# A change to a kernel

A Trainium2 kernel in raw Bass. Each change is traced through the code before it is run; then its result is given, and at the end why.

## The inputs

From the reference program:

~~~python
kernel_name = 'mk_xattn_ffn_d1_seqx_r4_8a6e81'
~~~

The reference program's inputs, by name, type and shape:

~~~text
x: float32 [16, 256, 256]
ctx_768: float32 [16, 77, 192]
L0_xattn_Wq: float32 [256, 512]
L0_xattn_Wk: float32 [192, 512]
L0_xattn_Wv: float32 [192, 512]
L0_xattn_Wo: float32 [512, 256]
L0_xattn_bo: float32 [256]
L0_ffn_wqkv: float32 [2, 256, 1536]
L0_ffn_q_scale: float32 [2, 64]
L0_ffn_k_scale: float32 [2, 64]
L0_ffn_wo: float32 [2, 512, 256]
L0_ffn_ln_g: float32 [2, 256]
L0_ffn_ln_b: float32 [2, 256]
L0_ffn_w1: float32 [2, 256, 1364]
L0_ffn_b1: float32 [2, 1364]
L0_ffn_w2: float32 [2, 682, 256]
L0_ffn_b2: float32 [2, 256]
~~~

## The kernel

This version passes the check below. Parts that the changes do not touch are left out, as marked.

~~~python
from contextlib import ExitStack
import numpy as np
import concourse.bass as bass
from concourse import mybir
F32 = mybir.dt.float32
F32R = mybir.dt.float32r
BF16 = mybir.dt.bfloat16
ALU = mybir.AluOpType
ACT = mybir.ActivationFunctionType
AX = mybir.AxisListType
P = 128
SEQS, T, D = 16, 256, 256
NT = T // P
KC = D // P
HEADS, DH = 8, 64
INNER = HEADS * DH
IC = INNER // P
CTX, CD = 77, 192
LAYERS = 2
ITEMS = LAYERS * SEQS
HID = int(D * 4 * 2 / 3)
FC = -(-HID // P)
TAIL = HID - (FC - 1) * P
TAIL_G = 64
# ... lines 25 to 31 left out
UNITS = 6
# ... lines 33 to 35 left out
def rope_tables():
    half = np.arange(0, DH, 2, dtype=np.float32)
    freq = np.arange(T, dtype=np.float32)[:, None] * (1.0 / 10000.0 ** (half / DH))[None, :]
    base = (half + 0.4 * DH) / (1.4 * DH)
# ... lines 40 to 44 left out
    out = np.empty((2, T, 2, DH), np.float32)
# ... lines 46 to 48 left out
    return np.ascontiguousarray(out.reshape(2, NT, P, 2, DH).transpose(2, 0, 1, 3, 4))
def masks():
    i, j = np.arange(P)[:, None], np.arange(P)[None, :]
    before = np.where(j < i, MASKED, 0.0)
    own = np.where(j > i, MASKED, 0.0)
    return np.concatenate([before, own, before, own, own, own, own, own], 1).astype(np.float32)
def at(n, per, k):
    if isinstance(n, int):
        return n * per + k
    i, c = n
    return i * (2 * per) + (c * per + k)
def of_parity(n):
    return 16 * (n // 2 + 1) if isinstance(n, int) else n[0] * 16 + 16 * (n[1] // 2 + 1)
def plus(n, d):
    return n + d if isinstance(n, int) else (n[0], n[1] + d)
def index(n):
    return n if isinstance(n, int) else n[0] * 2 + n[1]
def later(n):
    return not (isinstance(n, int) and n == 0)
def build(nc, x, ctx_in, xwq, xwk, xwv, xwo, xbo, wqkv, qsc, ksc, wo, lng, lnb, w1, b1, w2, b2, rope, mask, ident, out):
    ctx = ExitStack()
    with ctx:
        def sb(name, shape, dt=F32, where=ctx):
            return where.enter_context(nc.sbuf_tensor(name, shape, dt))
# ... lines 73 to 76 left out
        pb = ctx.enter_context(nc.psum_tensor("pb", [P, 8, 512], F32))
        id_f = sb("id_f", [P, P])
        id_b = sb("id_b", [P, P], BF16)
        mask_b = sb("mask_b", [P, 2, 512], BF16)
        half_neg = sb("half_neg", [P, 2 * HEADS])
        eps_t = sb("eps_t", [P, NT])
        cos_t = sb("cos_t", [P, LAYERS, NT, 2, DH])
        sin_t = sb("sin_t", [P, LAYERS, NT, 2, DH])
        b2_t = sb("b2_t", [P, LAYERS, D])
        bo_t = sb("bo_t", [P, D])
        b1_t = sb("b1_t", [P, LAYERS, 2, FC])
        lng_t = sb("lng_t", [P, LAYERS, KC])
        lnb_t = sb("lnb_t", [P, LAYERS, KC])
# ... lines 90 to 100 left out
        rope_raw = sb("rope_raw", [P, 2, NT, 2, DH], where=X)
        sc_t = sb("sc_t", [P, LAYERS, 2, 2, DH], where=X)
# ... lines 103 to 133 left out
        L = ctx.enter_context(ExitStack())
        x_cur = sb("x_cur", [P, NT, D], where=L)
        x_res = sb("x_res", [P, NT, D], where=L)
        x_orig = sb("x_orig", [P, NT, D], where=L)
# ... lines 138 to 144 left out
        qk_t = sb("qk_t", [P, 2, IC, T], where=L)
        v_t = sb("v_t", [P, 2, NT, INNER], where=L)
        p_t = sb("p_t", [P, 3, 512], where=L)
        pt_t = sb("pt_t", [P, 2, 512], where=L)
        s_nm = sb("s_nm", [P, UNITS, 4], where=L)
        s_sum = sb("s_sum", [P, UNITS, 4], where=L)
        s_inv = sb("s_inv", [P, UNITS, 4], where=L)
# ... lines 152 to 154 left out
        x1b = sb("x1b", [P, NT, D], where=L)
# ... lines 156 to 163 left out
        gl = sb("gl", [P, 2, T], where=L)
# ... lines 165 to 191 left out
        cur_load, res_load, orig_load, shift, x2_store = [sem(n) for n in (
            "cur_load", "res_load", "orig_load", "shift", "x2_store")]
        pe_xt, act_xhi, dve_xlo = sem("pe_xt"), sem("act_xhi"), sem("dve_xlo")
        pe_qkv, act_sq, act_v = sem("pe_qkv"), sem("act_sq"), sem("act_v")
        dve_ss, dve_cl, dve_rope = sem("dve_ss"), sem("dve_cl"), sem("dve_rope")
# ... lines 197 to 199 left out
        pe_pt, act_pt, pe_av, act_ohi, dve_olo = sem("pe_pt"), sem("act_pt"), sem("pe_av"), sem("act_ohi"), sem("dve_olo")
        pe_wo, dve_x1, pool_x1b, pool_x1o = sem("pe_wo"), sem("dve_x1"), sem("pool_x1b"), sem("pool_x1o")
        dve_bst, dve_bmv, pool_eps, pool_rst, dve_h = [sem(n) for n in ("dve_bst", "dve_bmv", "pool_eps", "pool_rst", "dve_h")]
        pe_ht, act_h, dve_hhi, dve_hlo = sem("pe_ht"), sem("act_h"), sem("dve_hhi"), sem("dve_hlo")
        pe_w1, act_gelu, dve_hg, dve_hghi, pool_hglo = [sem(n) for n in ("pe_w1", "act_gelu", "dve_hg", "dve_hghi", "pool_hglo")]
# ... lines 205 to 218 left out
        def x_roles(g):
            whole = isinstance(g, int)
            a = None if whole and g >= SEQS else g
            b = None if whole and not 1 <= g <= SEQS else plus(g, -1)
            d = None if whole and g < 2 else plus(g, -2)
            return a, b, d, (g if whole else g[1]) % 2
        def l_iterations(eng, run, between):
            for layer in range(LAYERS):
                first = layer * SEQS
                between(first)
                run(first)
                between(first + 1)
                run(first + 1)
                between(first + 2)
                peeled = 2 if layer else 4
                for g in range(first + 2, first + peeled):
                    run(g)
                ends = first + SEQS - (2 if layer else 0)
                with eng.Fori((first + peeled) // 2, ends // 2) as i:
                    for u in range(2):
                        run((i, u), layer)
            for g in range(ITEMS - 2, ITEMS + 2):
                run(g)
        def l_roles(g):
            a = g if not isinstance(g, int) or g < ITEMS else None
            b = plus(g, -1) if not isinstance(g, int) or 1 <= g <= ITEMS else None
# ... lines 245 to 250 stand in the diff
            return n // SEQS if isinstance(n, int) else layer
        def seq_of(n, layer):
            return n % SEQS if isinstance(n, int) else n[0] * 2 + (n[1] - layer * SEQS)
        def shifted(t):
            whole = t[:]
            return bass.AP(tensor=whole.tensor, offset=whole.offset, ap=[list(whole.ap[0]), [T + 1, KC], [1, T]])
        block = ctx.enter_context(nc.Block())
        @block.sync
        def _(sp):
            nonlocal CONSTS
            sp.dma_start(id_f[:], ident).then_inc(const_in, 16)
            sp.dma_start(raw_a[:, 0:KC * INNER].rearrange("p (c n) -> p c n", c=KC),
                         xwq.rearrange("(c p) n -> p c n", p=P)).then_inc(raw_a_in, 16)
            sp.dma_start(raw_a[:, KC * INNER:KC * INNER + IC * D].rearrange("p (c n) -> p c n", c=IC),
                         xwo.rearrange("(c p) n -> p c n", p=P)).then_inc(raw_a_in, 16)
            def load_x(n):
                par = (n if isinstance(n, int) else n[1]) % 2
                sp.dma_start(x_in[:, par], one(x_rows, index(n))).then_inc(x_load[par], 16)
                sp.dma_start(c_in[0:CTX, par, 0:CD],
                             ctx_in[bass.ds(index(n), 1)].rearrange("o s d -> s (o d)")).then_inc(c_load[par], 16)
            sp.wait_ge(zero_made, 1)
            load_x(0)
# ... lines 273 to 280 left out
            for layer in range(LAYERS):
                consts.append((b2_t[:, layer], b2[layer].partition_broadcast(P)))
                consts.append((b1_t[:, layer], b1[layer]))
# ... lines 284 to 305 left out
            def run_x(g):
# ... lines 307 to 312 left out
                if not isinstance(g, int) or g < SEQS - 2:
# ... lines 314 to 316 left out
                    load_x(plus(a, 2))
# ... lines 318 to 338 left out
            def run_l(g, layer=None):
                a, b, c, par = l_roles(g)
                if c is not None:
# ... lines 342 to 347 left out
                    if layer_of(c, layer) == LAYERS - 1:
                        sp.dma_start(x_orig[:], one(x1_dram, seq_of(c, layer))).then_inc(orig_load, 16)
                if a is not None and not (isinstance(a, int) and a == ITEMS - 1):
                    sp.wait_ge(pe_xt, at(a, 1, 1))
                    sp.dma_start(x_cur[:], one(y_dram, seq_of(plus(a, 1), layer))).then_inc(cur_load, 16)
                if c is not None:
                    sp.wait_ge(dve_x2, at(c, 1, 1))
                    dst = out_rows if layer_of(c, layer) == LAYERS - 1 else y_dram
# ... lines 356 to 378 left out
        def _(pe):
            def bank(b):
                return pb[:, b]
# ... lines 382 to 399 left out
            def x_scores(b, par, u):
# ... lines 401 to 406 left out
                for k in range(4):
                    r = odd * DH
                    mm = pe.matmul(pb[:, 2 + u % 2, k * P:k * P + CTX], xq_t[r:r + DH, par, k, t * P:t * P + P],
                                   xk_t[r:r + DH, par, k, :], start=True, stop=True)
# ... lines 411 to 418 left out
            def x_values(b, par, u):
# ... lines 420 to 423 left out
                for k in range(4):
                    h = 2 * k + odd
                    r, col = odd * DH, (k % 2) * T + t * P
                    mm = pe.matmul(pb[r:r + DH, 6 + k // 2, col:col + P], x_v[0:CTX, par, h * DH:h * DH + DH],
# ... lines 428 to 460 left out
            def run_x(g):
# ... lines 462 to 490 left out
                if a is not None and not (isinstance(a, int) and a == SEQS - 1):
                    x_turn(plus(a, 1), 1 - par)
# ... lines 493 to 501 left out
            def project(a, t, part):
                b = QKV_BANK[t, part]
                if part < 2 and b < 4 and later(a):
                    pe.wait_ge(act_qkt, at(plus(a, -1), 4, b + 1))
                if part == 2 and b == 2 and later(a):
                    pe.wait_ge(act_qkt, at(plus(a, -1), 4, 3))
                cols = slice(part * INNER, part * INNER + INNER)
                mm = split_product(bank(b), [(xt_hi[:, c * T + t * P:c * T + t * P + P],
                                              xt_lo[:, c * T + t * P:c * T + t * P + P],
                                              wqkv_hi[:, c, cols], wqkv_lo[:, c, cols]) for c in range(KC)], (True,))
                mm.then_inc(pe_qkv, 1)
            def turn_h(c):
                pe.wait_ge(dve_h, at(c, 1, 1))
                for k in range(KC):
                    for t in range(NT):
                        mm = pe.transpose(pb[:, 7, k * T + t * P:k * T + t * P + P], h_n[:, t, k * P:k * P + P], id_f[:])
                mm.then_inc(pe_ht, 1)
            def hidden(a, c, m):
                if m == 0:
                    pe.wait_ge(dve_hhi, at(c, 1, 1))
                    pe.wait_ge(dve_hlo, at(c, 1, 1))
                if m == 2 and a is not None:
                    pe.wait_ge(act_v, at(a, NT, NT))
                if m >= 3:
                    pe.wait_ge(dve_hg, at(c, FC, m - 2))
                for part in range(2 if m < FC - 1 else 1):
                    n = 2 * m + part
                    mm = split_product(pb[:, W1_BANK[m], part * T:part * T + T],
                                       [(w1_hi[:, k, n], w1_lo[:, k, n], h_hi[:, k], h_lo[:, k]) for k in range(KC)],
                                       (True,))
                mm.then_inc(pe_w1, 1)
            def scores(a, b, c, u):
# ... lines 534 to 551 stand in the diff
                pe.wait_ge(dve_pn, at(b, UNITS, u + 1))
                if u == 0 and a is not None:
                    pe.wait_ge(dve_rope, at(a, NT, 2))
                if u >= 2:
                    pe.wait_ge(act_pt, at(b, UNITS, u - 1))
                for k in range(4):
                    mm = pe.transpose(pb[:, 3 + u % 2, k * P:k * P + P], p_t[:, u % 3, k * P:k * P + P], id_f[:])
                mm.then_inc(pe_pt, 1)
            def weigh(a, b, c, par, u):
                pe.wait_ge(act_pt, at(b, UNITS, u + 1))
                if u == 0:
                    pe.wait_ge(act_v, at(b, NT, NT))
                    if c is not None:
                        pe.wait_ge(dve_hg, at(c, FC, FC))
                    elif a is not None:
                        pe.wait_ge(act_v, at(a, NT, NT))
                if u < 4:
                    for k, h in enumerate(heads_of(u)):
                        r, col = (h % 2) * DH, (h // 2 % 2) * T + P
                        for t in range(NT):
                            mm = pe.matmul(pb[r:r + DH, 5 + h // 4, col:col + P],
                                           v_t[:, par, t, h * DH:h * DH + DH],
                                           pt_t[:, u % 2, (2 * k + t) * P:(2 * k + t) * P + P],
                                           start=(t == 0), stop=(t == NT - 1))
                else:
                    for k, h in enumerate(heads_of(u)):
                        r, col = (h % 2) * DH, (h // 2 % 2) * T
                        mm = pe.matmul(pb[r:r + DH, 5 + h // 4, col:col + P], v_t[:, par, 0, h * DH:h * DH + DH],
                                       pt_t[:, u % 2, k * P:k * P + P], start=True, stop=True)
                mm.then_inc(pe_av, 1)
            def feed(c, n):
                t, k = n // FC, n % FC
                if n == 0:
                    pe.wait_ge(dve_hg, at(c, FC, FC))
                if t == 0:
                    pe.wait_ge(dve_hghi, at(c, FC, k + 1))
                    pe.wait_ge(pool_hglo, at(c, FC, k + 1))
                rows = slice(t * P, t * P + P)
                for j, (s, m) in enumerate(((hg_hi, w2_hi), (hg_hi, w2_lo), (hg_lo, w2_hi))):
                    mm = pe.matmul(pb[:, 7, t * D:t * D + D], s[:, k, rows], m[:, k],
                                   start=(k == 0 and j == 0), stop=(k == FC - 1 and j == 2))
                if n == NT * FC - 1:
                    mm.then_inc(pe_w2, 1)
            def run_l(g, layer=None):
                a, b, c, par = l_roles(g)
                if a is not None:
                    pe.wait_ge(act_xhi, at(a, 1, 1))
                    pe.wait_ge(dve_xlo, at(a, 1, 1))
                    for t in range(NT):
                        for part in range(2):
                            project(a, t, part)
                    for t in range(NT):
                        project(a, t, 2)
                if c is not None:
                    turn_h(c)
# ... lines 607 to 626 stand in the diff
                            pe.wait_ge(pool_qk, at(a, NT, NT))
                        if k == 2 and b is None:
                            pe.wait_ge(act_v, at(a, NT, 1))
                        for j in range(2):
                            for t in range(NT):
                                col = (2 * k + j) * P
                                mm = pe.transpose(pb[:, k, j * T + t * P:j * T + t * P + P],
                                                  r_cos[:, t, col:col + P], id_f[:])
                        mm.then_inc(pe_qkt, 1)
                    if not (isinstance(a, int) and a == ITEMS - 1):
                        turn_x(plus(a, 1))
                if b is not None:
                    pe.wait_ge(act_ohi, at(b, 2, 2))
                    pe.wait_ge(dve_olo, at(b, 2, 2))
                    if isinstance(b, int) and b == SEQS:
                        pe.wait_ge(w_lo, WEIGHT["wo1"])
                    if c is not None:
                        pe.wait_ge(dve_x2, at(c, 1, 1))
                    for t in range(NT):
                        rows = slice(t * P, t * P + P)
                        mm = split_product(pb[:, 7, t * D:t * D + D],
                                           [(o_hi[:, k, rows], o_lo[:, k, rows], wo_hi[:, k], wo_lo[:, k])
# ... lines 649 to 660 left out
        def _(act):
            def split_hi(name, src, dst):
                nc.scalar.activation(dst, src, ACT.Copy).then_inc(w_hi, 1)
# ... lines 664 to 666 left out
            def x_turned(a):
                act.wait_ge(x_tr, at(a, 1, 1))
                nc.scalar.activation(xn_hi[:].rearrange("p c t -> p (c t)"), pb[:, 0], ACT.Copy).then_inc(x_thi, 1)
                act.wait_ge(c_tr, at(a, 1, 1))
                nc.scalar.activation(c_t[:], pb[:, 1, 0:2 * P].rearrange("p (c n) -> p c n", c=2)[:, :, 0:CTX],
                                     ACT.Copy).then_inc(c_cp, 1)
            def x_exps(b, u):
                act.wait_ge(x_max, at(b, XUNITS, u + 1))
                if later(b):
                    act.wait_ge(x_ptr, at(plus(b, -1), XUNITS, u + 1))
                for k in range(4):
                    e = nc.scalar.activation(x_p[:, u, k, :], pb[:, 2 + u % 2, k * P:k * P + CTX], ACT.Exp,
                                             bias=x_nm[:, u, k:k + 1], scale=1.0, accum_out=x_sum[:, u, k:k + 1])
                e.then_inc(x_exp, 1)
            def x_probs_copy(b, u):
                act.wait_ge(x_ptr, at(b, XUNITS, u + 1))
                nc.scalar.activation(x_pt[0:CTX, u].rearrange("p k n -> p (k n)"), pb[0:CTX, u % 2],
                                     ACT.Copy).then_inc(x_ptc, 1)
            def run_x(g):
# ... lines 686 to 691 left out
                if a is not None:
                    for k in range(2):
                        act.wait_ge(x_pq, at(a, 2, k + 1))
                        nc.scalar.activation(xq_t[:, par, 2 * k:2 * k + 2].rearrange("p c t -> p (c t)"), pb[:, 4 + k],
                                             ACT.Copy, scale=DH ** -0.5).then_inc(x_cq, 1)
# ... lines 697 to 701 left out
                if a is not None:
                    act.wait_ge(x_pk, at(a, 1, 1))
                    nc.scalar.activation(xk_t[:, par], pb[:, 6].rearrange("p (c n) -> p c n", c=IC)[:, :, 0:CTX],
                                         ACT.Copy).then_inc(x_ck, 1)
                    act.wait_ge(x_pv, at(a, 1, 1))
                    nc.scalar.activation(x_v[0:CTX, par], pb[0:CTX, 7], ACT.Copy).then_inc(x_cv, 1)
                if b is not None:
                    x_probs_copy(b, 2)
                    x_probs_copy(b, 3)
                    act.wait_ge(x_av, at(b, XUNITS, XUNITS))
                    for k in range(2):
                        nc.scalar.activation(xo_hi_t[:, 2 * k:2 * k + 2].rearrange("p c t -> p (c t)"), pb[:, 6 + k],
                                             ACT.Copy).then_inc(x_ohi, 1)
                if a is not None and not (isinstance(a, int) and a == SEQS - 1):
                    x_turned(plus(a, 1))
                if isinstance(g, int) and g == 0:
                    act.wait_ge(raw_b_in, 32)
                    split_hi("wo0", raw_b[:, 0:IC * D].rearrange("p (c n) -> p c n", c=IC), wo_hi[:])
                    split_hi("w20", raw_b[:, IC * D:].rearrange("p (c n) -> p c n", c=FC), w2_hi[:])
                if isinstance(g, int) and g == SEQS - 1:
                    act.wait_ge(raw_a_in, 48)
                    split_hi("qkv0", raw_a[:].rearrange("p (c n) -> p c n", c=KC), wqkv_hi[:])
                if isinstance(g, int) and g == SEQS + 1:
                    act.wait_ge(raw_a_in, 64)
                    split_hi("w10", raw_a[:, 0:KC * W1C * P].rearrange("p (c m n) -> p c m n", c=KC, n=P), w1_hi[:])
            x_iterations(act, run_x)
            act.wait_ge(stage_l, 1)
            act.wait_ge(zero_made, 2)
            def x_hi(n):
# ... lines 731 to 736 stand in the diff
                act.wait_ge(dve_max, at(b, UNITS, j + 1))
# ... lines 738 to 744 stand in the diff
                a, b, c, par = l_roles(g)
                if a is not None:
                    for t in range(NT):
                        act.wait_ge(pe_qkv, at(a, 6, 2 * t + 2))
                        if later(a):
                            act.wait_ge(pool_qk, at(plus(a, -1), NT, t + 1))
                        nc.scalar.activation(r_sin[:, t].rearrange("p (j n) -> p j n", j=2), pb[:, 3 * t:3 * t + 2],
                                             ACT.Square).then_inc(act_sq, 1)
                if a is not None:
                    for t in range(NT):
                        act.wait_ge(pe_qkv, at(a, 6, 5 + t))
                        nc.scalar.activation(v_t[:, par, t], pb[:, 2 + 3 * t], ACT.Copy).then_inc(act_v, 1)
                if c is not None:
                    act.wait_ge(pe_ht, at(c, 1, 1))
                    ly = layer_of(c, layer)
                    for k in range(KC):
                        nc.scalar.activation(h_f[:, k], pb[:, 7, k * T:k * T + T], ACT.Identity,
                                             bias=lnb_t[:, ly, k:k + 1], scale=lng_t[:, ly, k:k + 1]).then_inc(act_h, 1)
# ... lines 763 to 790 stand in the diff
                                             ACT.Copy).then_inc(act_ohi, 1)
                if a is not None:
                    for k in range(4):
                        act.wait_ge(pe_qkt, at(a, 4, k + 1))
                        nc.scalar.activation(qk_t[:, k // 2, 2 * (k % 2):2 * (k % 2) + 2].rearrange("p c t -> p (c t)"),
                                             pb[:, k], ACT.Copy).then_inc(act_qkt, 1)
                    if not (isinstance(a, int) and a == ITEMS - 1):
                        x_hi(plus(a, 1))
            def between(g):
                if g == 0:
                    x_hi(0)
                elif g == SEQS:
                    act.wait_ge(raw_a_in, 80)
                    act.wait_ge(pe_qkv, 6 * SEQS)
                    split_hi("qkv1", raw_a[:].rearrange("p (c n) -> p c n", c=KC), wqkv_hi[:])
                elif g == SEQS + 1:
                    act.wait_ge(raw_b_in, 64)
                    act.wait_ge(pe_wo, SEQS)
                    split_hi("wo1", raw_b[:, 0:IC * D].rearrange("p (c n) -> p c n", c=IC), wo_hi[:])
                elif g == SEQS + 2:
                    act.wait_ge(pe_w2, SEQS)
                    split_hi("w21", raw_b[:, IC * D:].rearrange("p (c n) -> p c n", c=FC), w2_hi[:])
                    act.wait_ge(raw_a_in, 96)
                    act.wait_ge(pe_w1, FC * SEQS)
# ... lines 815 to 817 left out
        def _(dve):
# ... lines 819 to 833 left out
            def x_normed(a, par):
                dve.wait_ge(x_rst, at(a, 1, 1))
                dve.wait_ge(x_bmv, at(a, 1, 1))
                if later(a):
                    dve.wait_ge(x_tr, at(plus(a, -1), 1, 1))
# ... lines 839 to 860 left out
            def run_x(g):
# ... lines 862 to 872 left out
                if d is not None:
                    dve.wait_ge(x_wo, at(d, 1, 1))
                    dve.wait_ge(x_bias, at(d, 1, 1))
                    if later(d):
                        dve.wait_ge(x1_store, at(plus(d, -1), 16, 16))
                    nc.vector.tensor_tensor(x1_x[:].rearrange("p t d -> p (t d)"), pb[:, 1],
                                            x_b[:, par].rearrange("p t d -> p (t d)"), ALU.add).then_inc(x_res1, 1)
# ... lines 880 to 884 left out
                if ahead:
                    x_stats(plus(a, 1), 1 - par)
# ... lines 887 to 889 left out
                if d is not None:
                    dve.wait_ge(y_rst, at(d, 1, 1))
                    dve.wait_ge(y_bmv, at(d, 1, 1))
                    if later(d):
                        dve.wait_ge(y_store, at(plus(d, -1), 16, 16))
# ... lines 895 to 900 left out
                if ahead:
                    x_normed(plus(a, 1), 1 - par)
# ... lines 903 to 909 left out
                if ahead:
                    x_turned_lo(plus(a, 1))
                if isinstance(g, int) and g == 0:
                    dve.wait_ge(const_in, CONSTS)
                    nc.vector.tensor_copy(id_b[:], id_f[:]).then_inc(const_made, 1)
                    nc.vector.tensor_copy(mask_b[:], mask_raw[:]).then_inc(const_made, 1)
                    for layer in range(LAYERS):
                        for j, tab in enumerate((cos_t, sin_t)):
                            nc.vector.tensor_tensor(
                                tab[:, layer].rearrange("p t j d -> p t (j d)"),
                                rope_raw[:, j].rearrange("p t j d -> p t (j d)"),
                                sc_t[:, layer, j].rearrange("p j d -> p (j d)").unsqueeze(1).broadcast_to([P, NT, 2 * DH]),
# ... lines 922 to 936 left out
            def residual(c):
                dve.wait_ge(pe_wo, at(c, 1, 1))
                dve.wait_ge(res_load, at(c, 16, 16))
                if later(c):
                    dve.wait_ge(pool_x1b, at(plus(c, -1), 1, 1))
                nc.vector.tensor_tensor(x1[:, :, 0:3:2], pb[:, 7].rearrange("p (t c n) -> p t c n", t=NT, c=KC),
                                        x_res[:].rearrange("p t (c n) -> p t c n", c=KC), ALU.add).then_inc(dve_x1, 1)
            def stats_h(c):
                dve.wait_ge(shift, at(c, 48, 48))
                for t in range(NT):
                    e = nc.vector.bn_stats(l_st[:, t], x1[:, t, 0:2].rearrange("p c n -> p (c n)"))
                e.then_inc(dve_bst, 1)
                aggregate(l_mv, l_st, dve_bst, dve_bmv, c)
            def norm_h(c):
                dve.wait_ge(pool_rst, at(c, 1, 1))
                dve.wait_ge(dve_bmv, at(c, 1, 1))
                for t in range(NT):
                    e = nc.vector.tensor_scalar(h_n[:, t], x1[:, t, 0:2].rearrange("p c n -> p (c n)"), l_mv[:, t, 0:1],
                                                l_rs[:, t:t + 1], ALU.subtract, ALU.mult)
                e.then_inc(dve_h, 1)
            def split_h(c):
                dve.wait_ge(act_h, at(c, KC, KC))
                flat = lambda t: t[:].rearrange("p c t -> p (c t)")
                nc.vector.tensor_copy(flat(h_hi), flat(h_f)).then_inc(dve_hhi, 1)
                dve.wait_ge(dve_hhi, at(c, 1, 1))
                nc.vector.tensor_tensor(flat(h_lo), flat(h_f), flat(h_hi).bitcast(F32), ALU.subtract).then_inc(dve_hlo, 1)
            def squares(a, t):
                dve.wait_ge(act_sq, at(a, NT, t + 1))
                nc.vector.tensor_reduce(n_sq[:, t], r_sin[:, t].rearrange("p (h d) -> p h d", d=DH), AX.X,
# ... lines 966 to 971 stand in the diff
                    cos_t[:, ly, t].unsqueeze(2).broadcast_to([P, 2, HEADS, DH]), ALU.mult)
            def rotate_sin(a, t, layer):
                ly = layer_of(a, layer)
                dve.wait_ge(dve_ss, at(a, NT, t + 1))
                nc.vector.tensor_scalar(n_cl[:, t], n_sq[:, t], NORM_MIN_SQ, None, ALU.max).then_inc(dve_cl, 1)
                half = DH // 2
                qk = pb[:, 3 * t:3 * t + 2].rearrange("p j (h d) -> p j h d", d=DH)
                for s in range(2):
                    o = r_sin[:, t].rearrange("p (j h d) -> p j h d", j=2, d=DH)[:, :, :, s * half:s * half + half]
                    i = qk[:, :, :, half - s * half:DH - s * half]
                    w = sin_t[:, ly, t, :, s * half:s * half + half].unsqueeze(2).broadcast_to([P, 2, HEADS, half])
                    e = nc.vector.tensor_tensor(o, i, w, ALU.mult)
                e.then_inc(dve_rope, 1)
# ... lines 985 to 991 stand in the diff
                dve.wait_ge(act_exp, at(b, UNITS, u + 1))
                nc.vector.reciprocal(s_inv[:, u, 0:heads], s_sum[:, u, 0:heads]).then_inc(dve_rec, 1)
                dve.wait_ge(dve_rec, at(b, UNITS, u + 1))
                pu = p_t[:, u % 3].rearrange("p (k n) -> p k n", k=heads)
                nc.vector.tensor_tensor(pu, pu, s_inv[:, u, 0:heads].unsqueeze(2).broadcast_to(
                    [P, heads, 512 // heads]), ALU.mult).then_inc(dve_pn, 1)
            def gate(c, m, layer):
                ly = layer_of(c, layer)
                rows = P if m < FC - 1 else TAIL
                dve.wait_ge(act_gelu, at(c, FC, m + 1))
                if m == 0 and later(c):
                    dve.wait_ge(pool_hglo, at(plus(c, -1), FC, FC))
                nc.vector.scalar_tensor_tensor(out=hg[0:rows, m], in0=pb[0:rows, W1_BANK[m], 0:T],
                                               scalar=b1_t[0:rows, ly, 0, m:m + 1], in1=gl[0:rows, m % 2],
                                               op0=ALU.add, op1=ALU.mult).then_inc(dve_hg, 1)
            def gate_hi(c, m):
                rows = P if m < FC - 1 else TAIL
                dve.wait_ge(dve_hg, at(c, FC, m + 1))
                nc.vector.tensor_copy(hg_hi[0:rows, m], hg[0:rows, m]).then_inc(dve_hghi, 1)
            def run_l(g, layer=None):
                a, b, c, par = l_roles(g)
# ... lines 1013 to 1028 stand in the diff
                    split_h(c)
                if b is not None:
# ... lines 1031 to 1036 stand in the diff
                    if b is not None and m < 3:
                        norm_probs(b, m)
                    if c is not None and m < FC:
                        gate(c, m, layer)
                    if c is not None and m >= 1:
                        gate_hi(c, m - 1)
                if b is not None:
                    for j in range(3, UNITS + 1):
                        if j < UNITS:
                            maxes(b, j)
                        if j >= 4:
                            norm_probs(b, j - 1)
                if c is not None:
                    dve.wait_ge(pe_w2, at(c, 1, 1))
                    if layer_of(c, layer) == LAYERS - 1:
                        dve.wait_ge(pool_x1o, at(plus(c, -SEQS), 1, 1))
                    else:
                        dve.wait_ge(pool_x1b, at(c, 1, 1))
                    if not isinstance(c, int) or c >= 2:
                        dve.wait_ge(x2_store, at(plus(c, -2), 16, 16))
                    nc.vector.tensor_tensor(x2[:, par].rearrange("p t d -> p (t d)"), pb[:, 7],
                                            x1b[:].rearrange("p t d -> p (t d)"), ALU.add).then_inc(dve_x2, 1)
                if b is not None:
# ... lines 1060 to 1064 left out
                if a is not None and not (isinstance(a, int) and a == ITEMS - 1):
                    x_lo(plus(a, 1))
            def between(g):
                if g == 0:
                    dve.wait_ge(const_made, 2 + 2 * LAYERS)
# ... lines 1070 to 1080 left out
        def _(pool):
# ... lines 1082 to 1084 left out
            def deviation(var, eps_out, out, n, s_in, s_in_v, s_eps, s_out):
                pool.wait_ge(s_in, s_in_v)
                nc.gpsimd.tensor_tensor(eps_out, var, eps_t[:], ALU.add).then_inc(s_eps, 1)
                pool.wait_ge(s_eps, at(n, 1, 1))
                nc.gpsimd.tensor_tensor(out, eps_out, half_neg[:, 0:NT], ALU.pow).then_inc(s_out, 1)
            def x_bias_rows(a, par):
                pool.wait_ge(x_load[par], of_parity(a))
                nc.gpsimd.tensor_tensor(x_b[:, par], x_in[:, par], bo_t[:].unsqueeze(1).broadcast_to([P, NT, D]),
                                        ALU.add).then_inc(x_bias, 1)
            def run_x(g):
# ... lines 1095 to 1103 left out
                if ahead:
                    n = plus(a, 1)
                    deviation(x_mv[:, 0, :, 1], x_ve[:, 0], x_rs[:, 0], n, x_bmv, at(n, 1, 1), x_eps, x_rst)
                if d is not None and not (isinstance(d, int) and d >= SEQS - 2):
                    x_bias_rows(plus(d, 2), par)
# ... lines 1109 to 1115 left out
            def inverse_norms(a, t):
                pool.wait_ge(dve_cl, at(a, NT, t + 1))
                nc.gpsimd.tensor_tensor(n_inv[:, t], n_cl[:, t], half_neg[:], ALU.pow).then_inc(pool_inv, 1)
            def norm_qk(a, t):
                pool.wait_ge(dve_rope, at(a, NT, t + 1))
                nc.gpsimd.tensor_tensor(r_cos[:, t], r_cos[:, t], r_sin[:, t], ALU.add).then_inc(pool_sum, 1)
                pool.wait_ge(pool_inv, at(a, NT, t + 1))
                pool.wait_ge(pool_sum, at(a, NT, t + 1))
                rows = r_cos[:, t].rearrange("p (h d) -> p h d", d=DH)
                nc.gpsimd.tensor_tensor(rows, rows, n_inv[:, t].unsqueeze(2).broadcast_to([P, 2 * HEADS, DH]),
                                        ALU.mult).then_inc(pool_qk, 1)
            def run_l(g, layer=None):
                a, b, c, par = l_roles(g)
                if c is not None:
                    ly = layer_of(c, layer)
                    pool.wait_ge(dve_x1, at(c, 1, 1))
                    if later(c):
                        pool.wait_ge(dve_x2, at(plus(c, -1), 1, 1))
                    nc.gpsimd.tensor_tensor(x1b[:].rearrange("p t (c n) -> p t c n", c=KC), x1[:, :, 0:3:2],
                                            b2_t[:, ly].rearrange("p (c n) -> p c n", c=KC).unsqueeze(1).broadcast_to(
                                                [P, NT, KC, P]), ALU.add).then_inc(pool_x1b, 1)
                    deviation(l_mv[:, :, 1], l_ve[:], l_rs[:], c, dve_bmv, at(c, 1, 1), pool_eps, pool_rst)
# ... lines 1138 to 1155 stand in the diff
           L0_ffn_k_scale, L0_ffn_wo, L0_ffn_ln_g, L0_ffn_ln_b, L0_ffn_w1, L0_ffn_b1, L0_ffn_w2, L0_ffn_b2):
    import concourse.bacc as bacc
    from concourse.bass_utils import run_bass_kernel_spmd
    def rows_padded(w, rows):
        w = np.asarray(w)
        p = np.zeros(w.shape[:-2] + (rows,) + w.shape[-1:], w.dtype)
        p[..., :w.shape[-2], :] = w
        return p
    w1 = np.asarray(L0_ffn_w1)
    b1 = np.asarray(L0_ffn_b1)
    w1_p = np.zeros((LAYERS, D, W1C, P), w1.dtype)
    b1_p = np.zeros((LAYERS, P, 2, FC), b1.dtype)
    for m in range(FC):
        n = P if m < FC - 1 else TAIL
        for part in range(2):
            src = slice(part * HID + m * P, part * HID + m * P + n)
            chunk, to = (2 * m + part, 0) if m < FC - 1 else (W1C - 1, part * TAIL_G)
            w1_p[:, :, chunk, to:to + n] = w1[:, :, src]
            b1_p[:, to:to + n, part, m] = b1[:, src]
    by_channel = lambda v: np.ascontiguousarray(np.asarray(v).reshape(LAYERS, KC, P).transpose(0, 2, 1))
    arrays = {
        "x": np.asarray(x), "ctx": np.asarray(ctx_768),
# ... lines 1178 to 1181 left out
        "w1": w1_p.reshape(LAYERS, D, W1C * P), "b1": b1_p,
# ... lines 1183 to 1194 left out
~~~

## The check

Each version is built for the chip and then run in the instruction-level simulator with its race detector on. The run must end, and the outputs must be finite and agree with the reference within bounds. A version can fail by a data race, a semaphore race, a deadlock, NaN or inf, wrong values, a read of memory that it has not written, or a refusal by the build. The simulator fills memory that was never written with NaN and refuses most reads of bytes that still belong to an earlier tile. The race detector takes semaphore waits and drains, with what follows from them, as order. Queue order serves between TensorE's matmuls and transposes, except in the row-tile case below; on another engine it does not order a compute instruction's write after an earlier compute instruction's read, whatever the distance. It also counts as data races, when nothing orders them, two engines on one PSUM bank and 32-partition quadrant, reads included; two matmuls from different row tiles of one tiling mode into one bank and quadrant; and two Pool instructions in which different Q7 cores both read or both write the same 16 partitions, the cores being counted from each operand's start partition. A wait on an engine's compute instruction covers its earlier compute instructions. Most reads of SBUF or PSUM bytes last written under another tensor's name are refused, padding included.

## Change 1, to the kernel above

~~~diff
--- before.py
+++ after.py
@@ -245,6 +245,7 @@
             c = plus(g, -2) if not isinstance(g, int) or g >= 2 else None
             return a, b, c, (g if isinstance(g, int) else g[1]) % 2
         W1_BANK = [6, 7, 5, 6, 7, 5]
+        S_BANK = [2, 0, 1, 2, 0, 1]
         def heads_of(u):
             return range(u // 2 * 4 + u % 2, u // 2 * 4 + 4, 2) if u < 4 else range(u % 2, HEADS, 2)
         def layer_of(n, layer):
@@ -534,18 +535,18 @@
                 if u == 0:
                     pe.wait_ge(act_qkt, at(b, 4, 4))
                     if a is not None:
-                        pe.wait_ge(dve_rope, at(a, NT, 1))
-                if u == 2 and a is not None:
-                    pe.wait_ge(act_v, at(a, NT, 1))
+                        pe.wait_ge(act_v, at(a, NT, 1))
+                if u == 1 and a is not None:
+                    pe.wait_ge(dve_rope, at(a, NT, 1))
                 if u >= 3:
                     pe.wait_ge(act_exp, at(b, UNITS, u - 2))
                 win1 = u < 4
-                pe.matmul(bank(u % 3), id_b[:], mask_b[:, 0 if win1 else 1], start=True, stop=False, skip_group_check=True)
+                pe.matmul(bank(S_BANK[u]), id_b[:], mask_b[:, 0 if win1 else 1], start=True, stop=False, skip_group_check=True)
                 keys = T if win1 else P
                 for k, h in enumerate(heads_of(u)):
                     ch, r = h // 2, (h % 2) * DH
                     q_cols = slice(P, T) if win1 else slice(0, P)
-                    mm = pe.matmul(pb[:, u % 3, k * keys:k * keys + keys], qk_t[r:r + DH, 0, ch, q_cols],
+                    mm = pe.matmul(pb[:, S_BANK[u], k * keys:k * keys + keys], qk_t[r:r + DH, 0, ch, q_cols],
                                    qk_t[r:r + DH, 1, ch, 0:keys], start=False, stop=True, skip_group_check=True)
                 mm.then_inc(pe_s, 1)
             def turn_p(a, b, u):
@@ -607,20 +608,27 @@
                 if b is not None:
                     for u in range(3):
                         scores(a, b, c, u)
-                if c is not None:
-                    for m in range(FC):
+                for m in range(FC):
+                    if b is not None and m in (3, 4):
+                        turn_p(a, b, m - 3)
+                    if c is not None:
                         hidden(a, c, m)
-                for j in range(UNITS + 2):
+                if b is not None:
+                    scores(a, b, c, 3)
+                    turn_p(a, b, 2)
+                    scores(a, b, c, 4)
+                    scores(a, b, c, 5)
+                for j in range(UNITS):
+                    if c is not None:
+                        feed(c, 2 * j)
+                        feed(c, 2 * j + 1)
                     if b is not None:
-                        if j < 3:
-                            scores(a, b, c, j + 3)
-                        if j < UNITS:
+                        if j >= 3:
                             turn_p(a, b, j)
-                    if c is not None and 2 <= j:
-                        feed(c, 2 * j - 4)
-                        feed(c, 2 * j - 3)
-                    if b is not None and j >= 2:
-                        weigh(a, b, c, 1 - par, j - 2)
+                        if j != 3:
+                            weigh(a, b, c, 1 - par, j - (j > 3))
+                if b is not None:
+                    weigh(a, b, c, 1 - par, 5)
                 if a is not None:
                     for k in range(4):
                         if k == 0:
@@ -731,6 +739,23 @@
                 act.wait_ge(pe_xt, at(n, 1, 1))
                 dst = shifted(xt_hi)
                 nc.scalar.activation(dst, pb[:, 4].rearrange("p (c t) -> p c t", c=KC), ACT.Copy).then_inc(act_xhi, 1)
+            def gelu(c, m, layer):
+                ly = layer_of(c, layer)
+                act.wait_ge(pe_w1, at(c, FC, m + 1))
+                if m >= 2 or later(c):
+                    act.wait_ge(dve_hg, at(c, FC, m - 1))
+                w = W1_BANK[m]
+                if m < FC - 1:
+                    e = nc.scalar.activation(gl[:, m % 2], pb[:, w, T:2 * T], ACT.Gelu, bias=b1_t[:, ly, 1, m:m + 1])
+                else:
+                    e = nc.scalar.activation(gl[0:TAIL, m % 2], pb[TAIL_G:TAIL_G + TAIL, w, 0:T], ACT.Gelu,
+                                             bias=b1_t[TAIL_G:TAIL_G + TAIL, ly, 1, m:m + 1])
+                e.then_inc(act_gelu, 1)
+            def probs_copy(b, u):
+                act.wait_ge(pe_pt, at(b, UNITS, u + 1))
+                if u >= 2 or later(b):
+                    act.wait_ge(pe_av, at(b, UNITS, u - 1))
+                nc.scalar.activation(pt_t[:, u % 2], pb[:, 3 + u % 2], ACT.Copy).then_inc(act_pt, 1)
             def exps(b, j):
                 heads = 2 if j < 4 else 4
                 keys = 512 // heads
@@ -738,7 +763,8 @@
                 if j >= 3 or later(b):
                     act.wait_ge(pe_pt, at(b, UNITS, j - 2))
                 for k in range(heads):
-                    e = nc.scalar.activation(p_t[:, j % 3, k * keys:k * keys + keys], pb[:, j % 3, k * keys:k * keys + keys],
+                    e = nc.scalar.activation(p_t[:, j % 3, k * keys:k * keys + keys],
+                                             pb[:, S_BANK[j], k * keys:k * keys + keys],
                                              ACT.Exp, bias=s_nm[:, j, k:k + 1], scale=1.0, accum_out=s_sum[:, j, k:k + 1])
                 e.then_inc(act_exp, 1)
             def run_l(g, layer=None):
@@ -763,28 +789,18 @@
                 if b is not None:
                     for u in range(3):
                         exps(b, u)
-                if c is not None:
-                    ly = layer_of(c, layer)
-                    for m in range(FC):
-                        act.wait_ge(pe_w1, at(c, FC, m + 1))
-                        if m >= 2 or later(c):
-                            act.wait_ge(dve_hg, at(c, FC, m - 1))
-                        w = W1_BANK[m]
-                        if m < FC - 1:
-                            e = nc.scalar.activation(gl[:, m % 2], pb[:, w, T:2 * T], ACT.Gelu,
-                                                     bias=b1_t[:, ly, 1, m:m + 1])
-                        else:
-                            e = nc.scalar.activation(gl[0:TAIL, m % 2], pb[TAIL_G:TAIL_G + TAIL, w, 0:T], ACT.Gelu,
-                                                     bias=b1_t[TAIL_G:TAIL_G + TAIL, ly, 1, m:m + 1])
-                        e.then_inc(act_gelu, 1)
-                if b is not None:
-                    for j in range(UNITS):
-                        if j < 3:
-                            exps(b, j + 3)
-                        act.wait_ge(pe_pt, at(b, UNITS, j + 1))
-                        if j >= 2 or later(b):
-                            act.wait_ge(pe_av, at(b, UNITS, j - 1))
-                        nc.scalar.activation(pt_t[:, j % 2], pb[:, 3 + j % 2], ACT.Copy).then_inc(act_pt, 1)
+                for m in range(FC):
+                    if b is not None and m in (3, 4):
+                        probs_copy(b, m - 3)
+                    if c is not None:
+                        gelu(c, m, layer)
+                if b is not None:
+                    exps(b, 3)
+                    probs_copy(b, 2)
+                    for u in range(4, UNITS):
+                        exps(b, u)
+                    for u in range(3, UNITS):
+                        probs_copy(b, u)
                     act.wait_ge(pe_av, at(b, UNITS, UNITS))
                     for k in range(2):
                         nc.scalar.activation(o_hi[:, 2 * k:2 * k + 2].rearrange("p c t -> p (c t)"), pb[:, 5 + k],
@@ -966,6 +982,7 @@
                                         ALU.add).then_inc(dve_ss, 1)
             def rotate_cos(a, t, layer):
                 ly = layer_of(a, layer)
+                dve.wait_ge(pe_qkv, at(a, 6, 2 * t + 2))
                 nc.vector.tensor_tensor(
                     r_cos[:, t].rearrange("p (j h d) -> p j h d", j=2, d=DH),
                     pb[:, 3 * t:3 * t + 2].rearrange("p j (h d) -> p j h d", d=DH),
@@ -985,7 +1002,7 @@
             def maxes(b, j):
                 heads = 2 if j < 4 else 4
                 dve.wait_ge(pe_s, at(b, UNITS, j + 1))
-                nc.vector.tensor_reduce(s_nm[:, j, 0:heads], pb[:, j % 3].rearrange("p (k n) -> p k n", k=heads),
+                nc.vector.tensor_reduce(s_nm[:, j, 0:heads], pb[:, S_BANK[j]].rearrange("p (k n) -> p k n", k=heads),
                                         AX.X, ALU.max, negate=True).then_inc(dve_max, 1)
             def norm_probs(b, u):
                 heads = 2 if u < 4 else 4
@@ -1013,16 +1030,15 @@
                 if c is not None:
                     residual(c)
                 if a is not None:
+                    rotate_cos(a, 0, layer)
+                if c is not None:
+                    stats_h(c)
+                if a is not None:
                     squares(a, 0)
                 if c is not None:
-                    stats_h(c)
-                if a is not None:
-                    rotate_cos(a, 0, layer)
-                if c is not None:
                     norm_h(c)
                 if a is not None:
                     rotate_sin(a, 0, layer)
-                    squares(a, 1)
                 if b is not None:
                     maxes(b, 0)
                 if c is not None:
@@ -1031,6 +1047,7 @@
                     maxes(b, 1)
                     maxes(b, 2)
                 if a is not None:
+                    squares(a, 1)
                     rotate_cos(a, 1, layer)
                     rotate_sin(a, 1, layer)
                 for m in range(FC + 1):
@@ -1138,18 +1155,18 @@
                 if a is not None:
                     inverse_norms(a, 0)
                     norm_qk(a, 0)
-                    inverse_norms(a, 1)
                 if c is not None:
-                    if ly == LAYERS - 1:
-                        pool.wait_ge(pool_x1b, at(c, 1, 1))
-                        pool.wait_ge(orig_load, at(plus(c, -SEQS), 16, 16))
-                        nc.gpsimd.tensor_tensor(x1b[:], x1b[:], x_orig[:], ALU.add).then_inc(pool_x1o, 1)
                     for m in range(FC):
                         rows = P if m < FC - 1 else TAIL
                         pool.wait_ge(dve_hghi, at(c, FC, m + 1))
                         nc.gpsimd.tensor_tensor(hg_lo[0:rows, m], hg[0:rows, m], hg_hi[0:rows, m].bitcast(F32),
                                                 ALU.subtract).then_inc(pool_hglo, 1)
-                if a is not None:
+                    if ly == LAYERS - 1:
+                        pool.wait_ge(pool_x1b, at(c, 1, 1))
+                        pool.wait_ge(orig_load, at(plus(c, -SEQS), 16, 16))
+                        nc.gpsimd.tensor_tensor(x1b[:], x1b[:], x_orig[:], ALU.add).then_inc(pool_x1o, 1)
+                if a is not None:
+                    inverse_norms(a, 1)
                     norm_qk(a, 1)
             l_iterations(pool, run_l, lambda g: None)
 def kernel(x, ctx_768, L0_xattn_Wq, L0_xattn_Wk, L0_xattn_Wv, L0_xattn_Wo, L0_xattn_bo, L0_ffn_wqkv, L0_ffn_q_scale,
~~~

### Trace

1. Hunks in order.
- S_BANK = [2,0,1,2,0,1] is added for the score banks.
- `scores`: u=0 waits `act_v(a,1)`, u=1 waits `dve_rope(a,1)`, and the old u=2 wait goes. Both matmuls use `S_BANK[u]`.
- PE `run_l`: `turn_p` 0 and 1 go before `hidden` 3 and 4. Scores 3, turn_p 2 and scores 4 and 5 follow. A six-trip loop holds feeds, turns 3..5 and weighs, with weigh 5 last.
- ACT: `gelu` and `probs_copy` become functions, `exps` reads `S_BANK[j]`, and the order is interleaved.
- DVE: `rotate_cos` gains `dve.wait_ge(pe_qkv, at(a, 6, 2 * t + 2))`, and `maxes` uses S_BANK. `rotate_cos(a,0)` moves ahead of `squares(a,0)`, and `squares(a,1)` moves down.
- Pool: the `hg_lo` loop precedes the x1o add, and `inverse_norms(a,1)` moves last.

2. Score banks. Is each bank free when written? Bank 2 last held V of t=0. ACT reads it in the copy that raises `act_v`, and u=0 waits for `act_v(a,1)`. Banks 0 and 1 held q and k of t=0, and u=1 waits for `dve_rope(a,1)`. That increment follows `squares(a,0)`, which waits `act_sq(a,1)`, so both ACT's Square and DVE's reads are done. u=2 in bank 1 follows on the same queue. u=3 (bank 2) waits `act_exp` 1, u=4 (bank 0) waits 2, and u=5 (bank 1) waits 3. Each count names the unit that used that bank, and each exp waited for `dve_max`. With a None, bank 2 is covered by `act_qkt(b,4,4)`.

3. Row tiles. Bank 2 takes r=0 heads at u=0 and r=64 heads at u=3. The `act_exp` wait lies between them, and it follows `pe_s` of u=0. Banks 0 and 1 pair the same way.

4. PE order, middle trip with a, b and c present. It is scores 0,1,2; hidden 0,1,2; turn 0; hidden 3; turn 1; hidden 4,5; scores 3; turn 2; scores 4,5. Then j=0: feed 0,1, weigh 0; j=1: feed 2,3, weigh 1; j=2: feed 4,5, weigh 2; j=3: feed 6,7, turn 3; j=4: feed 8,9, turn 4, weigh 3; j=5: feed 10,11, turn 5, weigh 4; then weigh 5. All units and all 12 feeds occur once and in rising order, so the semaphore counts hold.

5. Can this circle? Turn 0 needs `dve_pn` 1, which DVE gives at m=0, and `dve_rope(a,2)`, given before that loop. ACT copy 0 follows gelu 2 and needs `pe_pt` 1, which needs only hidden 2 in front. Hidden 5 needs `dve_hg` 3, so gelu 2, which is ahead of the copies. ACT copy 2 needs `pe_pt` 3 and `pe_av` 1. Weigh 0 stands behind scores 5 (`act_exp` 3) and feeds 0 and 1 (`dve_hg` 6, `pool_hglo` 2), none of which needs exps 4. Exps 5 needs `pe_pt` 3 and `dve_max` 6. DVE's maxes 5 stands behind norm_probs 3, which needs `act_exp` 4, already given. Copy 3 needs `pe_pt` 4 and `pe_av` 2; weigh 3 needs `act_pt` 4. No cycle appears.

6. Slots. `pt_t` slot 0 is rewritten by copy 2 after `pe_av(b,1)`. Banks 3 and 4 are rewritten by turn u after `act_pt` u-1. `p_t` slot j%3 is rewritten after `pe_pt` j-2. These counts name the right users. Bank 7 takes feeds only after `dve_hg(c,6)`, so the last gelu and gate reads are over. Weigh 0 in bank 5, ahead of the weighs in bank 6, waits for the same count.

7. Transposes of `r_cos` into banks 0..3 follow weigh 5, which waits `act_pt` 6. That copy stands behind exps 5 on ACT, so all score reads are over.

8. Pool. `hg_lo` needs `dve_hghi`, which DVE raises without x1o or `pool_inv`. DVE's x2 add waits `pool_x1o` after feeds that need `pool_hglo`, and Pool supplies both in that order. `norm_qk(a,1)` is needed only at PE's k=0 transpose. No circle appears here either.

9. DVE `rotate_cos(a,0)`. Does its SBUF write meet an old reader? `r_cos[:,0]` was last read by PE transposes of a-1, which are earlier on PE than the projections behind `pe_qkv(a,2)`. The new wait covers them. The projected banks are also complete: the order is t0 q, t0 k, t1 q, t1 k, then V, so 2t+2 is the right count.

10. Does its PSUM read meet another engine? It reads `pb[:, 3 * t:3 * t + 2]`, banks 0 and 1 on all partitions. ACT reads the same `pb[:, 3 * t:3 * t + 2]` in the `ACT.Square`, after `act.wait_ge(pe_qkv, at(a, 6, 2 * t + 2))`. Before the change, `squares(a,0)` came first on DVE with `dve.wait_ge(act_sq, at(a, NT, t + 1))`, so Square had finished before the cos read. Now that wait comes after `rotate_cos(a,0)`.

11. Is there another order between the two? At g=0, a=0 and b=c=None. DVE goes to `rotate_cos(0,0)` on `pe_qkv >= 2`; ACT goes to Square t=0 on `pe_qkv >= 2`, with no `pool_qk` wait because `later(0)` is false. Neither waits on the other's increment, and `act_sq` 1 comes too late for DVE. Both are released by the same increment. The Trainium skill's PSUM page says that ScalarE and VectorE on one bank and quadrant collide even when both only read, and the check counts reads. In later trips `residual(c)` waits `pe_wo` and `res_load`, while Square adds a wait for the prior item's `pool_qk`; neither orders Square before the cos read.

12. For t=1, `squares(a,1)` still precedes `rotate_cos(a,1)`, so `act_sq` 2 orders that pair. `rotate_sin(a,0)` waits `dve_ss`, which is behind `act_sq` 1, so it is ordered too.

13. Weighing. The bank rotation, the interleaving and the Pool reorder hold in the printed lines. Values would be right in the simulator, since the collision is between two reads, and no hang is met. The fault is the unordered ACT Square and DVE cos read of banks 0 and 1 at t=0, present from the first item of this stage on every schedule. The forecast is a data race of the PSUM bank kind.

Verdict before the run: it fails with a data race (chance of passing: 4 in 100).

### Result

The version failed with a data race.

~~~text
PsumBankConflict: PSUM bank conflict (core 0): Activation READ(pb) and the earlier DVE READ(pb) both use PSUM bank 0, partitions 0-31, and nothing orders them: the earlier instruction is DVE instruction #462 and engine Activation is only synchronized with DVE instructions through #461.
Prior Instruction I-7224 : DVE TensorTensor wait:S[pe_qkv]>=2 out=[dt.float32@r_cos_set:[[2048, 128], [1, 1024]]] in=[dt.float32@pb_set:[[4096, 128], [1, 1024]], dt.float32@cos_t_set:[[512, 128], [64, 2], [0, 8], [1, 64]]] op=AluOpType.mult 
Current Instruction I-5541 : ACT Activation wait:S[pe_qkv]>=2 out=[dt.float32@r_sin_set:[[2048, 128], [1, 1024]]] in=[dt.float32@pb_set:[[4096, 128], [1, 1024]], 0, 1, 0] func=ActivationFunctionType.Square  update:S[act_sq]++1
~~~

## Trying a fix

Steps 10 and 11 found this. DVE I-7224 is `rotate_cos(0,0)` and ACT I-5541 the Square; both wait only for `pe_qkv>=2` and read PSUM bank 0. Moving `rotate_cos(a, 0, layer)` ahead of `squares(a, 0)` lost the `act_sq` order. The repair restores it at the moved read.

~~~diff
--- before.py
+++ after.py
@@ -983,5 +983,5 @@
             def rotate_cos(a, t, layer):
                 ly = layer_of(a, layer)
-                dve.wait_ge(pe_qkv, at(a, 6, 2 * t + 2))
+                dve.wait_ge(act_sq, at(a, NT, t + 1))
                 nc.vector.tensor_tensor(
                     r_cos[:, t].rearrange("p (j h d) -> p j h d", j=2, d=DH),
~~~

Square t raises `act_sq` only after its own `pe_qkv` wait, so the new wait orders the cos read behind Square and still behind the projections and the old `r_cos` transposes. ACT reaches Square with no need of this item's DVE work, and the same wait stood just after `residual(c)` before the change, so no circle is expected. `rotate_cos` stays ahead of `squares`. The remaining risk is a second fault in the larger reorder that this early conflict hid. Chance of passing: 88 in 100.

The patched version passed the check.

The run confirms that the `act_sq` wait ends the race and that no second fault was behind it in the check; the patched version was not run on a chip. The wait is a real order and cures the fault. It gives up the overlap of the t=0 cos read with ACT's Square, while `rotate_cos(a, 0, layer)` stays ahead of `squares(a, 0)`. At t=1 it repeats an order that `squares(a, 1)` already gives. The try says too much in that ACT reaches Square with no need of this item's DVE work: the projections behind `pe_qkv` wait for `dve_xlo` of the same item. DVE calls `x_lo(plus(a, 1))` at the end of the trip before, ahead of `rotate_cos` in its queue, so the new wait still closes no circle.

## Why change 1 failed

The rule is in the check and on the Trainium skill's PSUM page: two engines on one bank and quadrant collide on the chip when they access it at the same time, and the check refuses them when nothing orders them, reads against reads included. Before the change call order protected these lines: `squares(a, 0)` stood first, and its `act_sq` wait ended the Square before the cos read. On a chip (not run) an overlap would raise `PSUM_COLLISION` and mostly return wrong data to the readers.

The trace in hindsight. The forecast was right, and steps 10 and 11 decided it.

Step 8 is false in "`norm_qk(a,1)` is needed only at PE's k=0 transpose". ACT also needs it: the next item's Square for t=1 has `act.wait_ge(pool_qk, at(plus(a, -1), NT, t + 1))`, a count that includes both of the prior item's `norm_qk` calls, as step 11 half says. No circle follows, since Pool reaches it anyway.

The patched version differs from the failing one only in the one wait, so its pass settles, for the check, the doubts of steps 2 to 9 on score banks, interleaving, slots and the Pool order. Step 12's t=1 pair is ordered there as well.

To carry over. When a PSUM reader is moved ahead of another call on its own engine, list the waits that call supplied. A new wait on the producing matmul does not order the reader against a second engine that reads or writes the same bank and quadrant after the same count.
